# A change to a kernel

A Trainium2 kernel in raw Bass. Each change is traced through the code before it is run; then its result is given, and at the end why.

## The inputs

From the reference program:

~~~python
kernel_name = 'mk_sandwich_d1_jaxref_r8_02bf34'
~~~

The reference program's inputs, by name, type and shape:

~~~text
L0_attn_x: float32 [16, 256, 128]
L0_attn_W_in: float32 [128, 512]
L0_attn_b_in: float32 [512]
L0_attn_conv_w: float32 [256, 1, 4]
L0_attn_conv_b: float32 [256]
L0_attn_W_xp: float32 [256, 32]
L0_attn_b_xp: float32 [32]
L0_attn_W_dt: float32 [256, 256]
L0_attn_b_dt: float32 [256]
L0_attn_A_log: float32 [256, 16]
L0_attn_D_skip: float32 [256]
L0_attn_W_out: float32 [256, 128]
L0_attn_b_out: float32 [128]
L0_attn_alpha: float32 [128]
L0_attn_beta: float32 [128]
L0_ffn_weight: float32 [128, 128]
L0_ffn_bias: float32 [128]
~~~

## The kernel

This version passes the check below. Parts that the changes do not touch are left out, as marked.

~~~python
from contextlib import ExitStack
import concourse.bass as bass
from concourse import mybir
F32 = mybir.dt.float32
BF16 = mybir.dt.bfloat16
I32 = mybir.dt.int32
ALU = mybir.AluOpType
ACT = mybir.ActivationFunctionType
AX_X = mybir.AxisListType.X
P = 128
DM = 128
DI = 256
HALVES = DI // P
DS = 16
TAPS = 4
L = 256
# ... lines 17 to 22 stand in the diff
SG = 2
UNITS = (DS // SG) * PAIR
BANK = 512
EXP_LN_TABLE = 6
SILU_TABLE = 18
LAG_T, LAG_C, LAG_A = 2, 3, 4
LEAD = 3
DECAY_LEAD = 1
DECAYS, DIAGS, STATES, TERMS = 2, 4, 4, 4
DIRECT = (3, 6, 7)
SCALED_G = tuple(g for g in range(DS // SG) if g not in DIRECT)
SCALED_N = PAIR * len(SCALED_G)
ADDS = SCALED_N // PAIR - 1
DIRECTS = 2 * TC * PAIR * len(DIRECT)
LAG_D = 2
LN_EPS = 1e-5
STD_EPS = 1e-6
FP8_MAX = 448.0
EXP_BITS = 0x7F800000
FP8_LEAST = 2.0 ** -6
# ... lines 43 to 53 left out
def due(steps, name, at):
    return [k for k, place in enumerate(steps[name]) if place == at]
class Pair:
    def __init__(self, value, least=None):
        self.v = value
        self.least = value if least is None else least
    def plus(self, k):
        return Pair(self.v + k, self.least + k)
    def after(self, d):
        if isinstance(self.v, int):
            return self.v >= d
        assert self.least >= d
        return True
def nth(pair, per, k):
    return pair.v * per + k
def trailing(pair, par, n, lag, per=UNITS):
    if n >= lag:
        return pair, par, n - lag
    if not pair.after(1):
# ... lines 73 to 78 left out
def build_sandwich(nc, x, W_in, b_in, conv_w, conv_b, W_xp, b_xp, W_dt, b_dt, A_log, D_skip,
                   W_out, b_out, alpha, beta, ffn_w, ffn_b, out):
    ctx = ExitStack()
    with ctx:
# ... lines 83 to 86 left out
        def sem(name):
            return ctx.enter_context(nc.semaphore(name))
        x_all = sb("x_all", [P, (PAIRS + 1) * CH * DM])
        h2T = sb("h2T", [DM, PAIRS * TOK])
# ... lines 91 to 93 left out
        w_out = sb("w_out", [P, HALVES, DM])
        w_ffn = sb("w_ffn", [P, DM])
        w_ffnT = sb("w_ffnT", [P, DM])
# ... lines 97 to 110 left out
        bout_r = sb("bout_r", [P, DM])
        alpha_r = sb("alpha_r", [P, DM])
        beta_r = sb("beta_r", [P, DM])
        fb_r = sb("fb_r", [P, DM])
# ... lines 115 to 122 left out
        xn = sb("xn", [P, 2, CH * DM])
        xnb = sb("xnb", [P, 2, CH * DM])
        xnT = sb("xnT", [DM, PAIR, TAPS - 1 + L])
        pre = sb("pre", [P, HALVES, TOK])
        xc = sb("xc", [P, 2, HALVES, TOK])
        sz = sb("sz", [P, 2, HALVES, TOK])
        dt_v = sb("dt_v", [P, HALVES, TOK])
        dt_e = sb("dt_e", [P, HALVES, TOK])
        delta = sb("delta", [P, 2, HALVES, PAIR, L])
        u = sb("u", [P, HALVES, TOK])
# ... lines 133 to 142 left out
        yv = sb("yv", [P, HALVES, TOK])
        res = sb("res", [P, CH * DM])
        nrm = sb("nrm", [P, CH * DM])
# ... lines 146 to 152 left out
        h2 = sb("h2", [P, CH * DM])
        amax_p = sb("amax_p", [P, PAIRS])
        amax_1 = sb("amax_1", [P, 1])
        wq_amax = sb("wq_amax", [P, 1])
        wq_top = sb("wq_top", [1, 1])
        wq_scale = sb("wq_scale", [P, 4])
        wq_m = sb("wq_m", [P, 3, DM])
        wqT = sb("wqT", [P, DM], BF16)
        x_top = sb("x_top", [1, 1])
        x_scale = sb("x_scale", [P, 8])
        wqT_g = sb("wqT_g", [P, DM], BF16)
        bias_g = sb("bias_g", [P, DM])
        ones_row = sb("ones_row", [1, P])
        xq = sb("xq", [P, 2, TOK], BF16)
        fst = sb("fst", [P, CH, 6])
        fmv = sb("fmv", [P, 2, CH, 2])
        flog = sb("flog", [P, CH])
        frstd = sb("frstd", [P, 2, CH])
        fshift = sb("fshift", [P, 2, CH])
        state_flat = state[:, :, :, :, :].rearrange("p r h s t -> p (r h s t)")
        term_flat = term[:, :, :, :, :].rearrange("p r c s t -> p (r c s t)")
# ... lines 174 to 180 stand in the diff
        bbank = ps("bbank", [P, BANK])
        dve_waited = sem("dve_waited")
        pool_waited = sem("pool_waited")
        x_first = sem("x_first")
        x_second = sem("x_second")
        x_rest = sem("x_rest")
        w_in_loaded = sem("w_in_loaded")
        conv_loaded = sem("conv_loaded")
        tap_loaded = sem("tap_loaded")
        half_low = sem("half_low")
        half_exp = sem("half_exp")
        half_log = sem("half_log")
        half_delta = sem("half_delta")
        half_u = sem("half_u")
        wm_loaded = sem("wm_loaded")
        wr_loaded = sem("wr_loaded")
        wf_loaded = sem("wf_loaded")
        zeroed = sem("zeroed")
        ident_zero = sem("ident_zero")
        ident_ready = sem("ident_ready")
# ... lines 201 to 244 left out
        b_sum = sem("b_sum")
# ... lines 246 to 251 left out
        wq_step = sem("wq_step")
        wq_full = sem("wq_full")
        wq_T = sem("wq_T")
        wq_local = sem("wq_local")
        wq_row = sem("wq_row")
        wq_max = sem("wq_max")
        wq_global = sem("wq_global")
        x_local = sem("x_local")
        x_row = sem("x_row")
        x_max = sem("x_max")
        x_global = sem("x_global")
        xs_step = sem("xs_step")
        t_ready = sem("t_ready")
        m_step = sem("m_step")
        r_ready = sem("r_ready")
        xq_ready = sem("xq_ready")
        f_full = sem("f_full")
        f_stats = sem("f_stats")
        f_mv = sem("f_mv")
        f_log = sem("f_log")
# ... lines 272 to 279 stand in the diff
        XS_STEPS = 10
        B_STEPS = 8
        block = ctx.enter_context(nc.Block())
        first_banks = [drive[:, 0, 0, :], drive[:, 0, 1, :], drive[:, 1, 0, :], drive[:, 1, 1, :],
                       fbank[:, :], bbank[:, :], hT[:, 0, :], drive[:, 0, 0, :], drive[:, 0, 1, :]]
        def is_first(pr):
            return isinstance(pr.v, int) and pr.v == 0
        def is_last(pr):
            return isinstance(pr.v, int) and pr.v == PAIRS - 1
        def front_bank(pr, k):
            if is_first(pr):
                return first_banks[k]
            return bbank[:, :] if k == 8 else fbank[:, :]
        def back_bank(pr, k):
            if is_last(pr):
                return (bbank[:, :], fbank[:, :], drive[:, 0, 0, :], drive[:, 0, 1, :])[k]
            return bbank[:, :]
        def x_bank(early):
# ... lines 298 to 303 stand in the diff
                return None
            return q, (par + d) % 2
        def in_turn(step, groups):
            for g in groups:
                step(Pair(g), g % 2)
        def chunks(t):
            return t.rearrange("p (j d) -> p j d", d=DM)
        def on_chunks(row):
            return row.unsqueeze(1).to_broadcast([P, CH, row.shape[-1]])
        def column(vector):
            return vector.rearrange("(h p) -> p h", p=P)
        def row(vector):
            return vector.rearrange("(a n) -> a n", a=1).to_broadcast([P, vector.shape[0]])
        @block.sync
        def _(sp):
            slow = dict(allow_slow_non_contiguous=True)
            sp.dma_start(x_k[:, 0:CH, :], x_v[:, 0:CH, :]).then_inc(x_first, 16)
            sp.dma_start(w_ffn[:, :], ffn_w).then_inc(wf_loaded, 16)
            sp.dma_start(w_in[:, :], W_in).then_inc(w_in_loaded, 16)
            sp.dma_start(cw_r[:, :, :], conv_w.rearrange("(o d) a k -> o d (a k)", o=1).to_broadcast([P, DI, TAPS])).then_inc(tap_loaded, 16)
            sp.dma_start(cw[:, :, :], conv_w.rearrange("(h p) a k -> p h (a k)", p=P)).then_inc(conv_loaded, 16)
            sp.dma_start(bin_c[:, :], column(b_in), **slow).then_inc(conv_loaded, 16)
            sp.dma_start(cb[:, :], column(conv_b), **slow).then_inc(conv_loaded, 16)
            sp.dma_start(x_k[:, CH:2 * CH, :], x_v[:, CH:2 * CH, :]).then_inc(x_second, 16)
            sp.dma_start(w_dt[:, :, :], W_dt.rearrange("(h p) n -> p h n", p=P)).then_inc(wm_loaded, 16)
            sp.dma_start(bdt[:, :], column(b_dt), **slow).then_inc(wm_loaded, 16)
            sp.dma_start(w_xp[:, :, :], W_xp.rearrange("(h p) n -> p h n", p=P)).then_inc(wm_loaded, 16)
            sp.dma_start(bxp_r[:, :], row(b_xp)).then_inc(wm_loaded, 16)
            sp.dma_start(a_log[:, :, :], A_log.rearrange("(h p) n -> p h n", p=P)).then_inc(wm_loaded, 16)
            sp.dma_start(x_k[:, 2 * CH:PAIRS * CH, :], x_v[:, 2 * CH:, :]).then_inc(x_rest, 16)
            sp.dma_start(dskip[:, :], column(D_skip), **slow).then_inc(wr_loaded, 16)
            sp.dma_start(w_out[:, :, :], W_out.rearrange("(h p) n -> p h n", p=P)).then_inc(wr_loaded, 16)
            sp.dma_start(bout_r[:, :], row(b_out)).then_inc(wr_loaded, 16)
# ... lines 337 to 350 stand in the diff
            pool.memset(minus_half[:, :], -0.5).then_inc(consts_ready, 1)
            pool.memset(half[:, :], 0.5).then_inc(consts_ready, 1)
            pool.memset(ones_row[:, :], 1.0).then_inc(consts_ready, 1)
            pool.memset(x_all[:, PAIRS * TOK:], 0.0).then_inc(consts_ready, 1)
            pool.wait_ge(ident_zero, 1)
            pool.affine_select(out=ident[:, :], in_=ident[:, :], compare_op=ALU.not_equal, fill=1.0, base=0,
                               pattern=[[-1, P]], channel_multiplier=1).then_inc(ident_ready, 1)
            pool.wait_ge(consts_ready, 4)
            def front_root(pr):
                pool.wait_ge(ln1_var, nth(pr, 1, 1))
                if pr.after(1):
                    pool.wait_ge(xn_ready, nth(pr, 1, 0))
                nc.gpsimd.tensor_tensor(rstd1[:, :], var1[:, :], minus_half[:, :], ALU.pow).then_inc(ln1_rstd, 1)
            def front_residual(pr, par):
                pool.wait_ge(xn_ready, nth(pr, 1, 1))
                if pr.after(2):
                    pool.wait_ge(res_ready, nth(pr.plus(-1), 1, 0))
                if not pr.after(1):
                    pool.wait_ge(wr_loaded, 16 * 6)
                nc.gpsimd.tensor_tensor(chunks(xnb[:, par, :]), chunks(xn[:, par, :]), on_chunks(bout_r[:, :]), ALU.add)\
                    .then_inc(xnb_ready, 1)
            def front_u(pr, par):
                pool.wait_ge(delta_ready, nth(pr, 1, 1))
                d = delta[:, par, :, :, :].rearrange("p h b t -> p h (b t)")
                nc.gpsimd.tensor_tensor(u[:, :, :], d, xc[:, par, :, :], ALU.mult).then_inc(u_ready, 1)
            def diag_b(pr, par, n):
# ... lines 377 to 383 left out
                b_cols = Bt[:, par, g, b, :, :].rearrange("p c s -> p (c s)").unsqueeze(2).to_broadcast([P, TC * SG, P])
# ... lines 385 to 387 left out
            def add_terms(pr, par, n):
# ... lines 389 to 396 left out
                if k or pr.after(1):
                    pool.wait_ge(sum_done[b], nth(pr, 16 * ADDS, 16 * k))
                pool.sem_inc(pool_waited, 1)
                pool.dma_start(acc[:, par, b, :, :, :], term[:, j % TERMS, :, :, :], accum_op=ALU.add)\
                    .then_inc(sum_done[b], 16)
            def sum_states(pr, par):
                pool.wait_ge(direct_done, nth(pr, DIRECTS, DIRECTS))
                for b in range(PAIR):
                    total = ysumT[:, TC * b:TC * b + TC, :]
                    pool.wait_ge(sum_done[b], nth(pr, 16 * ADDS, 16 * ADDS))
                    nc.gpsimd.tensor_tensor(total, acc[:, par, b, :, 0, :], acc[:, par, b, :, 1, :], ALU.add).then_inc(ysum_part, 1)
                    pool.wait_ge(ysum_part, nth(pr, PAIR, b + 1))
                    nc.gpsimd.tensor_tensor(total, total, acc_d[:, par, b, :, :], ALU.add).then_inc(ysum_ready, 1)
            def back_gate(pr, par):
                pool.wait_ge(y_ready, nth(pr, 2, 2))
                nc.gpsimd.tensor_tensor(yv[:, :, :], yv[:, :, :], sz[:, par, :, :], ALU.mult).then_inc(gated, 1)
            def back_affine(pr):
                pool.wait_ge(b_normed, nth(pr, 2, 1))
                nc.gpsimd.tensor_tensor(chunks(nrm[:, :]), chunks(nrm[:, :]), on_chunks(alpha_r[:, :]), ALU.mult)\
                    .then_inc(b_affine, 1)
                pool.wait_ge(b_affine, nth(pr, 2, 1))
                nc.gpsimd.tensor_tensor(chunks(nrm[:, :]), chunks(nrm[:, :]), on_chunks(beta_r[:, :]), ALU.add)\
                    .then_inc(b_affine, 1)
            def back_sum(pr):
                pool.wait_ge(b_normed, nth(pr, 2, 2))
                x1 = x_all[:, bass.ds(pr.v * TOK, TOK)]
                nc.gpsimd.tensor_tensor(x1, x1, nrm[:, :], ALU.add).then_inc(b_sum, 1)
# ... lines 424 to 447 left out
            def slot(pr, par, front, back, units=UNITS):
                for n in range(units):
                    if units == UNITS and n + LEAD < units:
                        diag_b(pr, par, n + LEAD)
                    elif front:
# ... lines 453 to 460 left out
            nc.gpsimd.tensor_scalar(b_minus[:, :], bin_c[:, 0:HALVES], -1.0, None, ALU.mult).then_inc(edge_step, 1)
            nc.gpsimd.tensor_copy(cw_upto[:, 0, :], cw[:, :, 0]).then_inc(edge_step, 1)
            for tap in range(1, TAPS):
                pool.wait_ge(edge_step, 1 + tap)
                nc.gpsimd.tensor_tensor(cw_upto[:, tap, :], cw_upto[:, tap - 1, :], cw[:, :, tap], ALU.add).then_inc(edge_step, 1)
            for first in range(TAPS - 1):
                nc.gpsimd.tensor_tensor(edge[:, :, :, first],
                                        cw_upto[:, TAPS - 2 - first, :].unsqueeze(2).to_broadcast([P, HALVES, PAIR]),
                                        b_minus[:, :].unsqueeze(2).to_broadcast([P, HALVES, PAIR]), ALU.mult)\
                    .then_inc(edge_ready, 1)
            pool.wait_ge(edge_step, 1 + TAPS)
            nc.gpsimd.tensor_tensor(in_bias[:, :], cw_upto[:, TAPS - 1, :], bin_c[:, 0:HALVES], ALU.mult).then_inc(edge_ready, 1)
            pool.wait_ge(edge_ready, TAPS)
            nc.gpsimd.tensor_tensor(in_bias[:, :], in_bias[:, :], cb[:, :], ALU.add).then_inc(edge_ready, 1)
            front_root(Pair(1))
            for n in range(LEAD):
                diag_b(Pair(0), 0, n)
            front_residual(Pair(0), 0)
            slot(Pair(0), 0, True, False)
            with pool.Fori(0, (PAIRS - 2) // 2) as i:
                for k in range(2):
                    slot(Pair(i * 2 + (1 + k), 1 + k), 1 - k, True, True)
            slot(Pair(PAIRS - 1), 1, False, True)
            slot(Pair(PAIRS), 0, False, False, LAG_A)
            for k in range(3):
                back_root(Pair(PAIRS - 1), k)
            def round_up(grp, par):
# ... lines 488 to 505 stand in the diff
            def front_xnT(pr, early=False):
                act.wait_ge(xnT_full, nth(pr, 1, 1))
                nc.scalar.activation(xnT[:, :, TAPS - 1:], x_bank(early).rearrange("p (b t) -> p b t", b=PAIR), ACT.Copy)\
                    .then_inc(xnT_ready, 1)
            def normalize(dst, src, shift, scale):
                for j in range(CH):
                    last = nc.scalar.activation(dst(j), src(j), ACT.Identity, bias=shift[:, j:j + 1], scale=scale[:, j:j + 1])
                return last
            def part(t):
                return lambda j: t[:, DM * j:DM * j + DM]
            def tokens(pr):
                return lambda j: x_all[:, bass.ds(pr.v * TOK + DM * j, DM)]
            def front_norm(pr, par):
                act.wait_ge(ln1_shift, nth(pr, 1, 1))
                if pr.after(2):
                    act.wait_ge(xnb_ready, nth(pr.plus(-1), 1, 0))
                normalize(part(xn[:, par, :]), tokens(pr), shift1, rstd1).then_inc(xn_ready, 1)
            def back_norms(pr, k):
                act.wait_ge(b_shift, nth(pr, 3, k + 1))
                if k == 0:
                    normalize(part(nrm), part(res), bshift, bscale).then_inc(b_normed, 1)
                elif k == 1:
# ... lines 528 to 530 left out
            def front_xin(pr, h):
                act.wait_ge(front_full, nth(pr, 9, 1 + h))
                if pr.after(1):
# ... lines 534 to 536 left out
            def front_silu_x(pr, par):
                act.wait_ge(xin_ready, nth(pr, 2, 2))
                if pr.after(2):
# ... lines 540 to 542 left out
            def front_silu_z(pr, par, h):
                act.wait_ge(front_full, nth(pr, 9, 3 + h))
                if pr.after(2):
# ... lines 546 to 567 left out
            def exp_decay(pr, par, m):
# ... lines 569 to 574 left out
                for s in range(SG):
                    last = nc.scalar.activation(decay[:, g % DECAYS, h, :, s, 1:], delta[:, par, h, :, 1:],
                                                ACT.Exp, scale=a_neg[:, h, SG * g + s:SG * g + s + 1])
                last.then_inc(decay_ready, 1)
            def scale_c(pr, par, n, c):
# ... lines 580 to 592 left out
                for s in range(SG):
                    into = acc[:, par, b, c, s, :] if j < PAIR else term[:, j % TERMS, c, s, :]
                    last = nc.scalar.activation(into, hT[:, c, DI * s:DI * s + DI], ACT.Copy,
                                                scale=Ct[:, par, TC * b + c, SG * g + s:SG * g + s + 1])
                last.then_inc(term_ready, 1)
            def back_h2T(pr):
                act.wait_ge(back_full, nth(pr, 4, 4))
                nc.scalar.activation(h2T[:, bass.ds(pr.v * TOK, TOK)], back_bank(pr, 3), ACT.Copy).then_inc(h2T_ready, 1)
# ... lines 601 to 631 left out
            def slot(pr, par, front, back, units=UNITS):
                for n in range(units):
# ... lines 634 to 637 left out
                    elif front:
# ... lines 639 to 668 left out
                nc.scalar.activation(dt_e[:, h, :], dt_e[:, h, :], ACT.Ln, bias=1.0).then_inc((half_log, sp_log)[h], 1)
            act.wait_ge(a_neg_ready, 1)
            exp_decay(Pair(0), 0, 0)
            front_uT(Pair(0), 0, 0)
            for m in range(1, max(HALVES, DECAY_LEAD)):
                exp_decay(Pair(0), 0, m)
            front_xnT(Pair(1), early=True)
            slot(Pair(0), 0, True, False)
            with act.Fori(0, (PAIRS - 2) // 2) as i:
                for k in range(2):
                    slot(Pair(i * 2 + (1 + k), 1 + k), 1 - k, True, True)
            slot(Pair(PAIRS - 1), 1, False, True)
            slot(Pair(PAIRS), 0, False, False, LAG_C)
            for k in range(3):
                back_norms(Pair(PAIRS - 1), k)
            def scale_x(grp, par):
                act.wait_ge(h2T_ready, nth(grp, 1, 1))
                if grp.after(2):
                    act.wait_ge(r_ready, grp.v - 1)
                nc.scalar.activation(tq[:, par, :], h2T[:, bass.ds(grp.v * TOK, TOK)], ACT.Copy,
# ... lines 689 to 699 stand in the diff
            def last_root(grp, par):
                if grp.v == 0:
                    act.wait_ge(xs_step, XS_STEPS)
                act.wait_ge(f_mv, nth(grp, 1, 1))
                nc.scalar.activation(flog[:, :], fmv[:, par, :, 1], ACT.Ln, bias=x_scale[:, 7:8]).then_inc(f_log, 1)
                act.wait_ge(f_log, nth(grp, 1, 1))
                nc.scalar.activation(frstd[:, par, :], flog[:, :], ACT.Exp, scale=-0.5).then_inc(f_rstd, 1)
            def tail(grp, par):
                old, new = other(grp, par, -2), other(grp, par, 2)
                if old:
                    last_root(*old)
                if new:
                    scale_x(*new)
                if old:
                    last_norm(*old)
            act.wait_ge(xs_step, 3)
            in_turn(tail, range(-2, PAIRS + 2))
        @block.tensor
        def _(pe):
            front_read = [(xin_ready, 2, 1), (xin_ready, 2, 2), (sz_ready, 2, 1), (sz_ready, 2, 2),
                          (dt_ready, 2, 1), (dt_ready, 2, 2), (bc_ready, 3, 3), (uT_ready, 2, 1), (uT_ready, 2, 2)]
            back_read = [(y_ready, 2, 1), (y_ready, 2, 2), (res_ready, 1, 1), (h2T_ready, 1, 1)]
            def bank_free(reads, pr, k):
                if reads is front_read and is_first(pr) or reads is back_read and is_last(pr):
# ... lines 724 to 727 left out
            def front_transpose(pr, par, free=None, early=False):
# ... lines 729 to 731 left out
                for j in range(CH):
                    last = nc.tensor.transpose(x_bank(early)[:, P * j:P * j + P], xn[:, par, DM * j:DM * j + DM], ident[:, :])
                last.then_inc(xnT_full, 1)
            def front_in(pr, k):
                if k == 0:
                    pe.wait_ge(xnT_ready, nth(pr, 1, 1))
                    if pr.after(1):
# ... lines 739 to 751 left out
            def front_dt(pr, par, m):
                if m == 0:
                    pe.wait_ge(xc_ready, nth(pr, 1, 1))
                if m == 0 and pr.after(1):
                    pe.wait_ge(xnT_ready, nth(pr, 1, 2))
                bank_free(front_read, pr, 4 + m)
                for h in range(HALVES):
                    last = nc.tensor.matmul(front_bank(pr, 4 + m), w_dt[:, h, P * m:P * m + P], xc[:, par, h, :],
                                            start=(h == 0), stop=(h == HALVES - 1))
                last.then_inc(front_full, 1)
            def front_bc(pr, par):
                bank_free(front_read, pr, 6)
                for j in range(CH):
                    for h in range(HALVES):
                        last = nc.tensor.matmul(front_bank(pr, 6)[:, 2 * DS * j:2 * DS * (j + 1)], xc[:, par, h, P * j:P * j + P],
                                                w_xp[:, h, :], start=(h == 0), stop=(h == HALVES - 1))
                last.then_inc(front_full, 1)
            def front_ut(pr, k):
# ... lines 770 to 773 left out
                elif pr.after(2):
                    pe.wait_ge(res_ready, nth(pr.plus(-2), 1, 1))
                dst = front_bank(pr, 7 + k)
                for jj in range(2):
                    j = 2 * k + jj
                    for h in range(HALVES):
                        last = nc.tensor.transpose(dst[:, DI * jj + P * h:DI * jj + P * h + P],
                                                   u[:, h, P * j:P * j + P], ident[:, :])
                last.then_inc(front_full, 1)
            def drive_unit(pr, par, n):
# ... lines 784 to 788 left out
                for h in range(HALVES):
# ... lines 790 to 792 left out
                    for c in range(TC):
                        last = nc.tensor.matmul(dst[:, :, P * c:P * c + P], uT[:, par, TC * b + c, P * h:P * h + P],
                                                diag[:, n % DIAGS, c, :, :], start=True, stop=True)
                    last.then_inc(drive_ready, 1)
            def transpose_states(pr, par, n, c):
# ... lines 798 to 805 left out
                for s in range(SG):
                    for h in range(HALVES):
                        last = nc.tensor.transpose(hT[:, c, DI * s + P * h:DI * s + P * h + P],
                                                   state[:, n % STATES, h, s, P * c:P * c + P], ident[:, :])
                last.then_inc(hT_ready, 1)
            def back_y(pr, h):
# ... lines 812 to 814 left out
                for j in range(CH):
                    last = nc.tensor.transpose(back_bank(pr, h)[:, P * j:P * j + P], ysumT[:, j, P * h:P * h + P], ident[:, :])
                last.then_inc(back_full, 1)
            def back_out(pr):
                pe.wait_ge(gated, nth(pr, 1, 1))
                bank_free(back_read, pr, 2)
                for j in range(CH):
                    for h in range(HALVES):
                        last = nc.tensor.matmul(back_bank(pr, 2)[:, DM * j:DM * j + DM], yv[:, h, P * j:P * j + P],
                                                w_out[:, h, :], start=(h == 0), stop=(h == HALVES - 1))
                last.then_inc(back_full, 1)
            def back_transpose(pr, uT_next=True):
# ... lines 827 to 830 left out
                for j in range(CH):
                    last = nc.tensor.transpose(back_bank(pr, 3)[:, P * j:P * j + P], h2[:, DM * j:DM * j + DM], ident[:, :])
                last.then_inc(back_full, 1)
# ... lines 834 to 863 left out
            def amax_row(bank, column, local, row_ready):
                pe.wait_ge(local, 1)
                nc.tensor.transpose(bank[0:1, 0:P], column[:, :], ident[:, :]).then_inc(row_ready, 1)
            def amax_to_all(bank, top, top_ready, spread):
                pe.wait_ge(top_ready, 1)
                nc.tensor.transpose(bank[:, P:P + 1], top[:, :].to_broadcast([1, P]), ident[0:1, 0:1]).then_inc(spread, 1)
            def keep_warm(bank, count):
                for _ in range(count):
                    nc.tensor.transpose(bank[:, 0:P], ident[:, :], ident[:, :])
# ... lines 873 to 887 left out
            for h in range(HALVES):
                pe.wait_ge(xin_ready, 1 + h)
                for m in range(HALVES):
                    last = nc.tensor.matmul(front_bank(Pair(0), 4 + m), w_dt[:, h, P * m:P * m + P], xc[:, 0, h, :],
                                            start=(h == 0), stop=(h == HALVES - 1))
                    if h == HALVES - 1:
                        last.then_inc(front_full, 1)
# ... lines 895 to 898 left out
            for h in range(HALVES):
                pe.wait_ge((half_u, u_ready)[h], 1)
                for k in range(2):
                    for jj in range(2):
                        j = 2 * k + jj
                        last = nc.tensor.transpose(front_bank(Pair(0), 7 + k)[:, DI * jj + P * h:DI * jj + P * h + P],
                                                   u[:, h, P * j:P * j + P], ident[:, :])
                    if h == HALVES - 1:
                        last.then_inc(front_full, 1)
            slot(Pair(0), 0, True, False)
            with pe.Fori(0, (PAIRS - 2) // 2) as i:
                for k in range(2):
                    slot(Pair(i * 2 + (1 + k), 1 + k), 1 - k, True, True)
            slot(Pair(PAIRS - 1), 1, False, True)
            slot(Pair(PAIRS), 0, False, False, LAG_T)
            last_pair = Pair(PAIRS - 1)
            keep_warm(drive[:, 1, 1, :], 28)
            pe.wait_ge(h2T_ready, PAIRS - 1)
            for h in range(HALVES):
                back_y(last_pair, h)
            keep_warm(drive[:, 1, 1, :], 12)
            back_out(last_pair)
            back_transpose(last_pair, False)
            amax_row(hT[:, 1, :], amax_1, x_local, x_row)
            amax_to_all(hT[:, 1, :], x_top, x_max, x_global)
            def tail(grp, par):
                if grp.v == 0:
# ... lines 926 to 937 stand in the diff
        def _(dve):
            def front_stats(pr):
                for j in range(CH):
                    nc.vector.bn_stats(st[:, j, :], x_all[:, bass.ds(pr.v * TOK + DM * j, DM)]).then_inc(ln1_stats, 1)
                dve.wait_ge(ln1_stats, nth(pr, CH, CH))
                dve.sem_inc(dve_waited, 1)
                for j in range(CH):
                    nc.vector.bn_aggr(mv[:, j, :], st[:, j, :]).then_inc(ln1_mv, 1)
                dve.wait_ge(ln1_mv, nth(pr, CH, CH))
                nc.vector.tensor_scalar(var1[:, :], mv[:, :, 1], LN_EPS, None, ALU.add).then_inc(ln1_var, 1)
            def front_shift(pr):
                dve.wait_ge(ln1_rstd, nth(pr, 1, 1))
                nc.vector.scalar_tensor_tensor(out=shift1[:, :], in0=mv[:, :, 0], scalar=-1.0, in1=rstd1[:, :],
                                               op0=ALU.mult, op1=ALU.mult).then_inc(ln1_shift, 1)
            def front_low(pr):
                dve.wait_ge(dt_ready, nth(pr, 2, 2))
                nc.vector.tensor_scalar(dt_e[:, :, :], dt_v[:, :, :], SOFTPLUS_LINEAR, None, ALU.min)\
                    .then_inc(dt_low, 1)
            def front_bc(pr, par):
                dve.wait_ge(front_full, nth(pr, 9, 7))
                bc = front_bank(pr, 6)[:, 0:CH * 2 * DS].rearrange("p (b c n) -> p b c n", b=PAIR, c=TC)
                bias = bxp_r[:, 0:DS].rearrange("p (g s) -> p g s", s=SG).unsqueeze(1).to_broadcast([P, TC, DS // SG, SG])
                for b in range(PAIR):
                    nc.vector.tensor_tensor(Bt[:, par, :, b, :, :].rearrange("p g c s -> p c g s"),
                                            bc[:, b, :, 0:DS].rearrange("p c (g s) -> p c g s", s=SG), bias, ALU.add)\
                        .then_inc(bc_ready, 1)
                nc.vector.tensor_tensor(Ct[:, par, :, :], bc[:, :, :, DS:].rearrange("p b c n -> p (b c) n"),
                                        on_chunks(bxp_r[:, DS:]), ALU.add).then_inc(bc_ready, 1)
# ... lines 966 to 969 left out
            def scan_half(pr, par, n, h):
# ... lines 971 to 977 left out
                nc.vector.tensor_tensor_scan(state[:, n % STATES, h, :, :].rearrange("p s t -> p (s t)"),
                                             decay[:, g % DECAYS, h, b, :, :].rearrange("p s t -> p (s t)"),
                                             drive[:, n % 2, h, :], 0.0, ALU.mult, ALU.add).then_inc(scan_done, 1)
            def add_direct(pr, par, n):
# ... lines 982 to 985 left out
                if j == 0 and pr.after(1):
                    dve.wait_ge(ysum_ready, nth(pr.plus(-1), PAIR, 0))
                for s in range(SG):
                    for c in range(TC):
                        a = acc_d[:, par, b, c, :]
                        src = hT[:, c, DI * s:DI * s + DI]
# ... lines 992 to 994 left out
                        if j < PAIR and s == 0:
                            nc.vector.tensor_scalar(a, src, by, None, ALU.mult).then_inc(direct_done, 1)
                        else:
                            dve.wait_ge(direct_done, nth(pr, DIRECTS, directs(j, 0, c) if s else directs(j - PAIR, SG - 1, c)))
                            nc.vector.scalar_tensor_tensor(out=a, in0=src, scalar=by, in1=a, op0=ALU.mult, op1=ALU.add)\
                                .then_inc(direct_done, 1)
            def back_y(pr, par, h):
                dve.wait_ge(back_full, nth(pr, 4, h + 1))
                nc.vector.scalar_tensor_tensor(out=yv[:, h, :], in0=xc[:, par, h, :], scalar=dskip[:, h:h + 1],
                                               in1=back_bank(pr, h), op0=ALU.mult, op1=ALU.add).then_inc(y_ready, 1)
            def back_gate(pr, par):
                dve.wait_ge(y_ready, nth(pr, 2, 2))
                nc.vector.tensor_tensor(yv[:, :, :], yv[:, :, :], sz[:, par, :, :], ALU.mult).then_inc(gated, 1)
            def b_wait(pr, k):
                dve.wait_ge(b_step, nth(pr, B_STEPS, k))
            def stats_of(pr, src, k):
                for j in range(CH):
                    last = nc.vector.bn_stats(bst[:, j, :], src(j))
                last.then_inc(b_step, 1)
                b_wait(pr, k + 1)
                dve.sem_inc(dve_waited, 1)
                for j in range(CH):
                    last = nc.vector.bn_aggr(bmv[:, j, :], bst[:, j, :])
                last.then_inc(b_step, 1)
                b_wait(pr, k + 2)
            def shift_by(scale):
                nc.vector.scalar_tensor_tensor(out=bshift[:, :], in0=bmv[:, :, 0], scalar=-1.0, in1=scale[:, :],
                                               op0=ALU.mult, op1=ALU.mult).then_inc(b_shift, 1)
            def part(t):
                return lambda j: t[:, DM * j:DM * j + DM]
            def back_res(pr, par):
                dve.wait_ge(back_full, nth(pr, 4, 3))
                dve.wait_ge(xnb_ready, nth(pr, 1, 1))
                nc.vector.tensor_tensor(res[:, :], back_bank(pr, 2), xnb[:, par, :], ALU.add).then_inc(res_ready, 1)
            def back_spread(pr, par):
                dve.wait_ge(res_ready, nth(pr, 1, 1))
                stats_of(pr, part(res), 0)
                nc.vector.tensor_scalar(bvar[:, :], bmv[:, :, 1], DM / (DM - 1.0), None, ALU.mult).then_inc(b_var, 1)
            def back_block_scale(pr, par):
                dve.wait_ge(b_root, nth(pr, 3, 1))
                nc.vector.tensor_scalar(bstd2[:, :], bstd[:, :], STD_EPS, None, ALU.add).then_inc(b_step, 1)
# ... lines 1036 to 1039 left out
            def back_block_affine(pr, par):
                if is_last(pr):
                    dve.wait_ge(b_normed, nth(pr, 2, 1))
                    nc.vector.tensor_tensor(chunks(nrm[:, :]), chunks(nrm[:, :]), on_chunks(alpha_r[:, :]), ALU.mult)\
                        .then_inc(b_affine, 1)
                    dve.wait_ge(b_affine, nth(pr, 2, 1))
                    nc.vector.tensor_tensor(chunks(nrm[:, :]), chunks(nrm[:, :]), on_chunks(beta_r[:, :]), ALU.add)\
# ... lines 1047 to 1049 left out
                nc.vector.tensor_scalar(bvar[:, :], bmv[:, :, 1], LN_EPS, None, ALU.add).then_inc(b_var, 1)
# ... lines 1051 to 1053 left out
            def back_sum(pr, par):
                if is_last(pr):
                    dve.wait_ge(b_normed, nth(pr, 2, 2))
                    x1 = x_all[:, bass.ds(pr.v * TOK, TOK)]
                    nc.vector.tensor_tensor(x1, x1, nrm[:, :], ALU.add).then_inc(b_sum, 1)
                dve.wait_ge(b_sum, nth(pr, 1, 1))
                dve.sem_inc(dve_waited, 1)
                stats_of(pr, lambda j: x_all[:, bass.ds(pr.v * TOK + DM * j, DM)], 6)
                nc.vector.tensor_scalar(bvar[:, :], bmv[:, :, 1], LN_EPS, None, ALU.add).then_inc(b_var, 1)
# ... lines 1063 to 1067 left out
            def back_amax(pr):
                dve.wait_ge(h2_ready, nth(pr, 1, 1))
                nc.vector.tensor_reduce(amax_p[:, bass.ds(pr.v, 1)], h2[:, :], AX_X, ALU.max,
                                        apply_absolute_value=True).then_inc(amax_ready, 1)
            def back_h2T(pr):
                dve.wait_ge(back_full, nth(pr, 4, 4))
                nc.vector.tensor_copy(h2T[:, bass.ds(pr.v * TOK, TOK)], back_bank(pr, 3)).then_inc(h2T_ready, 1)
# ... lines 1075 to 1103 left out
            def fp8_scale(amax, dst, s, k):
# ... lines 1105 to 1108 left out
                nc.vector.tensor_scalar(dst[:, 1:2], dst[:, 2:3], FP8_MAX, None, ALU.mult).then_inc(s, 1)
# ... lines 1110 to 1124 left out
            for tap in range(TAPS):
                nc.vector.tensor_tensor(w_tap[:, tap, :], w_in[:, 0:DI], cw_r[:, :, tap], ALU.mult).then_inc(taps_ready, 1)
# ... lines 1127 to 1131 left out
            nc.vector.tensor_scalar(t, w_ffnT[:, :], wq_scale[:, 1:2], None, ALU.mult).then_inc(wq_step, 1)
# ... lines 1133 to 1135 left out
            nc.vector.tensor_scalar(m, m, FP8_LEAST, ROUND_AT, ALU.max, ALU.mult).then_inc(wq_step, 1)
            dve.wait_ge(wq_step, 6)
            nc.vector.tensor_tensor(r, t, m, ALU.add).then_inc(wq_step, 1)
# ... lines 1139 to 1144 left out
            nc.vector.tensor_scalar(dt_v[:, 1, :], front_bank(Pair(0), 5), bdt[:, 1:2], None, ALU.add).then_inc(dt_ready, 1)
# ... lines 1146 to 1150 left out
            nc.vector.tensor_scalar(a_neg[:, :, :], a_exp[:, :, :], -1.0, None, ALU.mult).then_inc(a_neg_ready, 1)
            front_bc(Pair(0), 0)
            d = delta[:, 0, :, :, :].rearrange("p h b t -> p h (b t)")
            for h in range(HALVES):
# ... lines 1155 to 1158 left out
                nc.vector.tensor_tensor(u[:, h, :], d[:, h, :], xc[:, 0, h, :], ALU.mult).then_inc((half_u, u_ready)[h], 1)
# ... lines 1160 to 1165 left out
            with dve.Fori(0, (PAIRS - 2) // 2) as i:
                for k in range(2):
                    slot(Pair(i * 2 + (1 + k), 1 + k), 1 - k, True, True)
            slot(Pair(PAIRS - 1), 1, False, True)
            last_pair = Pair(PAIRS - 1)
# ... lines 1171 to 1173 left out
            for b in range(PAIR):
                total = ysumT[:, TC * b:TC * b + TC, :]
                dve.wait_ge(sum_done[b], nth(last_pair, 16 * ADDS, 16 * ADDS))
                nc.vector.tensor_tensor(total, acc[:, 1, b, :, 0, :], acc[:, 1, b, :, 1, :], ALU.add).then_inc(ysum_part, 1)
                dve.wait_ge(ysum_part, nth(last_pair, PAIR, b + 1))
                nc.vector.tensor_tensor(total, total, acc_d[:, 1, b, :, :], ALU.add).then_inc(ysum_ready, 1)
# ... lines 1180 to 1185 left out
            dve.wait_ge(amax_ready, PAIRS)
            nc.vector.tensor_reduce(amax_1[:, :], amax_p[:, :], AX_X, ALU.max).then_inc(x_local, 1)
            dve.wait_ge(x_row, 1)
            nc.vector.tensor_reduce(x_top[:, :], hT[0:1, 1, 0:P], AX_X, ALU.max).then_inc(x_max, 1)
            back_h2T(last_pair)
            dve.wait_ge(x_global, 1)
            fp8_scale(hT[:, 1, P:P + 1], x_scale, xs_step, 0)
            def to_units():
                inverse, g, s_, sg, eps = (x_scale[:, k:k + 1] for k in range(3, 8))
                nc.vector.tensor_scalar(inverse, x_scale[:, 0:1], wq_scale[:, 0:1], 1.0 / FP8_MAX ** 2,
                                        ALU.mult, ALU.mult).then_inc(xs_step, 1)
# ... lines 1197 to 1201 left out
                nc.vector.tensor_scalar(sg, g, s_, None, ALU.mult).then_inc(xs_step, 1)
                nc.vector.tensor_scalar(wqT_g[:, :], wqT[:, :], g, None, ALU.mult).then_inc(xs_step, 1)
                dve.wait_ge(xs_step, 8)
                nc.vector.tensor_scalar(bias_g[:, :], fb_r[:, :], sg, None, ALU.mult).then_inc(xs_step, 1)
                nc.vector.tensor_scalar(eps, sg, sg, LN_EPS, ALU.mult, ALU.mult).then_inc(xs_step, 1)
            def round_at(grp, par):
                dve.wait_ge(t_ready, nth(grp, 1, 1))
                nc.vector.tensor_scalar(mq[:, par, :].bitcast(I32), tq[:, par, :].bitcast(I32), EXP_BITS, None,
                                        ALU.bitwise_and).then_inc(m_step, 1)
                dve.wait_ge(m_step, nth(grp, 2, 1))
                nc.vector.tensor_scalar(mq[:, par, :], mq[:, par, :], FP8_LEAST, ROUND_AT, ALU.max, ALU.mult)\
                    .then_inc(m_step, 1)
            def rounded(grp, par):
                dve.wait_ge(r_ready, nth(grp, 1, 1))
                if grp.after(2):
                    dve.wait_ge(f_full, grp.v - 1)
                nc.vector.tensor_tensor(xq[:, par, :], rq[:, par, :], mq[:, par, :], ALU.subtract).then_inc(xq_ready, 1)
            def last_stats(grp, par):
                dve.wait_ge(f_full, nth(grp, 1, 1))
# ... lines 1221 to 1227 stand in the diff
                for j in range(CH):
                    last = nc.vector.bn_aggr(fmv[:, par, j, :], fst[:, j, :])
                last.then_inc(f_mv, 1)
            def shift(grp, par):
                dve.wait_ge(f_rstd, nth(grp, 1, 1))
                nc.vector.scalar_tensor_tensor(out=fshift[:, par, :], in0=fmv[:, par, :, 0], scalar=-1.0,
                                               in1=frstd[:, par, :], op0=ALU.mult, op1=ALU.mult).then_inc(f_shift, 1)
            def tail(grp, par):
                this, new = other(grp, par, 0), other(grp, par, 1)
                if this:
                    rounded(*this)
                if new:
                    round_at(*new)
                if other(grp, par, -2):
                    shift(*other(grp, par, -2))
                if other(grp, par, -1):
                    last_stats(*other(grp, par, -1))
# ... lines 1245 to 1250 stand in the diff
_OUTS = [((BATCH, L, DM), 'float32')]
def kernel(**inputs):
    import numpy as _np
    import concourse.bacc as _bacc
    from concourse import mybir as _mybir
    from concourse.bass_utils import run_bass_kernel_spmd as _run
    nc = _bacc.Bacc("TRN2", target_bir_lowering=False, num_devices=1)
    arrays, args = {}, []
    for name in _INS:
        a = _np.ascontiguousarray(inputs[name])
        arrays[f"in_{name}_dram"] = a
        args.append(nc.dram_tensor(f"in_{name}_dram", a.shape, _mybir.dt.from_np(a.dtype), kind="ExternalInput").ap())
    for i, (shape, dtype) in enumerate(_OUTS):
        dt = _mybir.dt.from_np(_np.dtype(dtype))
        args.append(nc.dram_tensor(f"out_{i}_dram", shape, dt, kind="ExternalOutput").ap())
    build_sandwich(nc, *args)
    r = _run(nc, [arrays], core_ids=[0])
    return r.results[0]["out_0_dram"]
~~~

## The check

Each version is built for the chip and then run in the instruction-level simulator with its race detector on. The run must end, and the outputs must be finite and agree with the reference within bounds. A version can fail by a data race, a semaphore race, a deadlock, NaN or inf, wrong values, a read of memory that it has not written, or a refusal by the build. The simulator fills memory that was never written with NaN and refuses most reads of bytes that still belong to an earlier tile.

## Change 1, to the kernel above

~~~diff
--- before.py
+++ after.py
@@ -17,6 +17,8 @@
 BATCH = 16
 PAIR = 2
 PAIRS = BATCH // PAIR
+FN = 4
+ADDED = PAIRS - 2
 TC = L // P
 CH = PAIR * TC
 TOK = PAIR * L
@@ -174,7 +176,7 @@
         tq, mq, rq = (state_flat[:, 2 * TOK * k:2 * TOK * (k + 1)].rearrange("p (r n) -> p r n", r=2)
                           for k in range(3))
         cw_r = state_flat[:, 0:DI * TAPS].rearrange("p (d k) -> p d k", k=TAPS)
-        fn = term_flat[:, 0:4 * TOK].rearrange("p (r n) -> p r n", r=4)
+        fn = term_flat[:, 0:FN * TOK].rearrange("p (r n) -> p r n", r=FN)
         drive = ps("drive", [P, 2, HALVES, SG * L])
         hT = ps("hT", [P, TC, SG * DI])
         fbank = ps("fbank", [P, BANK])
@@ -272,8 +274,12 @@
         f_rstd = sem("f_rstd")
         f_shift = sem("f_shift")
         f_norm = sem("f_norm")
-        x1_stored = sem("x1_stored")
-        stored = [sem("added_%d" % k) for k in range(4)]
+        f_sum = sem("f_sum")
+        f_sum_early = sem("f_sum_early")
+        f_sum_late = sem("f_sum_late")
+        f_late = sem("f_late")
+        added = [sem("added_%d" % k) for k in range(FN)]
+        stored = sem("stored")
         x_v = x.rearrange("b l d -> (b l) d").rearrange("(k p) d -> p k d", p=P)
         out_v = out.rearrange("b l d -> (b l) d").rearrange("(k p) d -> p k d", p=P)
         x_k = x_all[:, :].rearrange("p (k d) -> p k d", d=DM)
@@ -298,6 +304,10 @@
             return hT[:, 1, :] if early else fbank[:, :]
         def f_bank(g):
             return drive[:, g // 2 % 2, g % 2, :]
+        def f_chunk(g, j):
+            if g == PAIRS - 1 and j >= CH // 2:
+                return hT[:, 0, DM * (j - CH // 2):DM * (j - CH // 2) + DM]
+            return f_bank(g)[:, DM * j:DM * j + DM]
         def other(grp, par, d):
             q = grp.plus(d)
             if isinstance(q.v, int) and not 0 <= q.v < PAIRS:
@@ -337,14 +347,17 @@
             sp.dma_start(alpha_r[:, :], row(alpha)).then_inc(wr_loaded, 16)
             sp.dma_start(beta_r[:, :], row(beta)).then_inc(wr_loaded, 16)
             sp.dma_start(fb_r[:, :], row(ffn_b)).then_inc(wr_loaded, 16)
-            with sp.Fori(0, PAIRS // 2) as i:
-                for par in range(2):
-                    pr = Pair(i * 2 + par, par)
-                    sp.wait_ge(b_sum, nth(pr, 1, 1))
-                    sp.dma_start(out_v[:, bass.ds(pr.v * CH, CH), :], x_k[:, bass.ds(pr.v * CH, CH), :]).then_inc(x1_stored, 16)
-            sp.wait_ge(x1_stored, 16 * PAIRS)
-            for k in range(4):
-                sp.wait_ge(stored[k], 16 * PAIRS // 4)
+            for g in range(PAIRS - 1):
+                if g < ADDED:
+                    sp.wait_ge(added[g % FN], 16 * (g // FN + 1))
+                else:
+                    sp.wait_ge(f_sum, 1)
+                sp.dma_start(out_v[:, CH * g:CH * g + CH, :], x_k[:, CH * g:CH * g + CH, :]).then_inc(stored, 16)
+            for k, part_done in enumerate((f_sum_late, f_sum_early)):
+                first = CH * (PAIRS - 1) + CH // 2 * (1 - k)
+                sp.wait_ge(part_done, 1)
+                sp.dma_start(out_v[:, first:first + CH // 2, :], x_k[:, first:first + CH // 2, :]).then_inc(stored, 16)
+            sp.wait_ge(stored, 16 * (PAIRS + 1))
         @block.gpsimd
         def _(pool):
             pool.memset(ident[:, :], 0.0).then_inc(ident_zero, 1)
@@ -488,18 +501,22 @@
                 pool.wait_ge(t_ready, nth(grp, 1, 1))
                 pool.wait_ge(m_step, nth(grp, 2, 2))
                 nc.gpsimd.tensor_tensor(rq[:, par, :], tq[:, par, :], mq[:, par, :], ALU.add).then_inc(r_ready, 1)
-            def add_to_out(grp, par):
+            def add_to_x(grp, par):
                 pool.wait_ge(f_norm, nth(grp, 1, 1))
-                pool.dma_start(out_v[:, CH * grp.v:CH * grp.v + CH, :], chunks(fn[:, grp.v % 4, :]), accum_op=ALU.add)\
-                    .then_inc(stored[grp.v % 4], 16)
+                x_g = x_all[:, TOK * grp.v:TOK * grp.v + TOK]
+                if grp.v < ADDED:
+                    pool.dma_start(x_g, fn[:, grp.v % FN, :], accum_op=ALU.add).then_inc(added[grp.v % FN], 16)
+                elif grp.v == ADDED:
+                    nc.gpsimd.tensor_tensor(x_g, x_g, fn[:, grp.v % FN, :], ALU.add).then_inc(f_sum, 1)
+                else:
+                    half_g = x_all[:, TOK * grp.v:TOK * grp.v + TOK // 2]
+                    nc.gpsimd.tensor_tensor(half_g, half_g, fn[:, grp.v % FN, 0:TOK // 2], ALU.add).then_inc(f_sum_early, 1)
             def tail(grp, par):
                 old, new = other(grp, par, -3), other(grp, par, 1)
                 if new:
                     round_up(*new)
                 if old:
-                    if old[0].v == 0:
-                        pool.wait_ge(x1_stored, 16 * PAIRS)
-                    add_to_out(*old)
+                    add_to_x(*old)
             in_turn(tail, range(-1, PAIRS + 3))
         @block.scalar
         def _(act):
@@ -689,11 +706,11 @@
                                      scale=x_scale[:, 1:2]).then_inc(t_ready, 1)
             def last_norm(grp, par):
                 act.wait_ge(f_shift, nth(grp, 1, 1))
-                if grp.after(4):
-                    act.wait_ge(stored[grp.v % 4], 16 * (grp.v // 4))
-                for j in range(CH):
-                    last = nc.scalar.activation(fn[:, grp.v % 4, DM * j:DM * j + DM],
-                                                f_bank(grp.v)[:, DM * j:DM * j + DM],
+                if grp.after(FN):
+                    act.wait_ge(added[grp.v % FN], 16 * (grp.v // FN))
+                for j in range(CH // 2 if is_last(grp) else CH):
+                    last = nc.scalar.activation(fn[:, grp.v % FN, DM * j:DM * j + DM],
+                                                f_chunk(grp.v, j),
                                                 ACT.Identity, bias=fshift[:, par, j:j + 1],
                                                 scale=frstd[:, par, j:j + 1])
                 last.then_inc(f_norm, 1)
@@ -926,12 +943,16 @@
                     pe.wait_ge(xs_step, XS_STEPS)
                 if grp.after(4):
                     pe.wait_ge(f_norm, grp.v - 3)
-                nc.tensor.matmul(f_bank(grp.v).rearrange("p (j d) -> p j d", d=DM), ones_row[:, :],
-                                 bias_g[0:1, :].unsqueeze(1).to_broadcast([1, CH, DM]), start=True, stop=False)
+                parts = 2 if is_last(grp) else 1
+                for k in range(parts):
+                    bank = hT[:, 0, :] if k else f_bank(grp.v)
+                    nc.tensor.matmul(bank[:, 0:TOK // parts].rearrange("p (j d) -> p j d", d=DM), ones_row[:, :],
+                                     bias_g[0:1, :].unsqueeze(1).to_broadcast([1, CH // parts, DM]), start=True, stop=False)
                 pe.wait_ge(xq_ready, nth(grp, 1, 1))
                 for j in range(CH):
-                    last = nc.tensor.matmul(f_bank(grp.v)[:, DM * j:DM * j + DM], xq[:, par, P * j:P * j + P],
-                                            wqT_g[:, :], start=False, stop=(j == CH - 1))
+                    last = nc.tensor.matmul(f_chunk(grp.v, j), xq[:, par, P * j:P * j + P],
+                                            wqT_g[:, :], start=False,
+                                            stop=(j == CH - 1 or is_last(grp) and j == CH // 2 - 1))
                 last.then_inc(f_full, 1)
             in_turn(tail, range(PAIRS))
         @block.vector
@@ -1221,7 +1242,7 @@
                 if grp.after(2):
                     dve.wait_ge(f_norm, grp.v - 1)
                 for j in range(CH):
-                    last = nc.vector.bn_stats(fst[:, j, :], f_bank(grp.v)[:, DM * j:DM * j + DM])
+                    last = nc.vector.bn_stats(fst[:, j, :], f_chunk(grp.v, j))
                 last.then_inc(f_stats, 1)
                 dve.wait_ge(f_stats, nth(grp, 1, 1))
                 dve.sem_inc(dve_waited, 1)
@@ -1245,6 +1266,17 @@
             tail(Pair(-1), 1)
             to_units()
             in_turn(tail, range(PAIRS + 2))
+            last_par, buf = (PAIRS - 1) % 2, (PAIRS - 1) % FN
+            late = fn[:, buf, TOK // 2:]
+            dve.wait_ge(f_shift, PAIRS)
+            dve.wait_ge(added[buf], 16 * ((PAIRS - 1) // FN))
+            for j in range(CH // 2, CH):
+                nc.vector.tensor_scalar(fn[:, buf, DM * j:DM * j + DM], f_chunk(PAIRS - 1, j),
+                                        frstd[:, last_par, j:j + 1], fshift[:, last_par, j:j + 1], ALU.mult, ALU.add)\
+                    .then_inc(f_late, 1)
+            dve.wait_ge(f_late, CH // 2)
+            x_late = x_all[:, PAIRS * TOK - TOK // 2:PAIRS * TOK]
+            nc.vector.tensor_tensor(x_late, x_late, late, ALU.add).then_inc(f_sum_late, 1)
 _INS = ['L0_attn_x', 'L0_attn_W_in', 'L0_attn_b_in', 'L0_attn_conv_w', 'L0_attn_conv_b', 'L0_attn_W_xp',
         'L0_attn_b_xp', 'L0_attn_W_dt', 'L0_attn_b_dt', 'L0_attn_A_log', 'L0_attn_D_skip', 'L0_attn_W_out',
         'L0_attn_b_out', 'L0_attn_alpha', 'L0_attn_beta', 'L0_ffn_weight', 'L0_ffn_bias']
~~~

### Trace

1. The hunks in order.
 - Constants: FN = 4, ADDED = PAIRS - 2 = 6.
 - `fn` view: the same 4 × 512 floats, with the literal 4 renamed FN.
 - Semaphores: `x1_stored` and the list `stored` go; `f_sum`, `f_sum_early`, `f_sum_late`, `f_late`, `added[0..3]` and a single `stored` come.
 - `f_chunk`: group 7's chunks 2 and 3 move to `hT[:, 0, 0:256]`.
 - Sync: the early x1 stores go; seven group stores and two half stores come.
 - GpSimd: the accumulate targets `x_all` for groups 0-5; a tensor_tensor serves group 6 and the first half of group 7.
 - ScalarE `last_norm`: waits on `added`; does only two chunks for group 7.
 - TensorE tail: two bias matmuls and two banks for group 7.
 - VectorE: `last_stats` reads `f_chunk`, and an epilogue normalizes and adds group 7's second half.

2. Sizes. PAIRS = 8, TC = 2, CH = 4, TOK = 512 and DM = 128, so CH*DM = TOK. `hT` is [128, 2, 512] fp32, so `hT[:, 0, :]` is one full 2 KiB bank. `x_all` holds 9 groups of 512; group 7 is columns 3584:4096 and `x_late` is 3840:4096, which is chunks 2 and 3. No SBUF or PSUM tensor is added. Net semaphores are nine new for five old; the full list is partly left out, but the chip has 256 and four more is small.

3. Counts on `added`. Groups 0..5 issue DMAs on `added[g % 4]`: indices 0 and 1 reach 32, and indices 2 and 3 reach 16. Sync waits 16 for g = 0..3 and 32 for g = 4, 5. ScalarE waits `16 * (grp.v // FN)` = 16 for groups 4..7, on indices 0..3. VectorE waits `added[3]` at 16 * (7 // 4) = 16. All are reachable.
 Can two DMAs in flight mix counts on `added[0]`? Group 4's DMA waits `f_norm` >= 5, and `last_norm(4)` first waits `added[0]` >= 16, so group 0's DMA has landed before group 4's is issued. Index 1 works the same way with groups 1 and 5. Closed.

4. Sync stores. `stored` gets 16 from each of 7 + 2 DMAs = 144, and the final wait is 16 * 9 = 144, with no intermediate wait. The half stores: k = 0 pairs `f_sum_late` with first = 28 + 2 = 30; k = 1 pairs `f_sum_early` with first = 28. VectorE's late half is chunks 30 and 31, GpSimd's early half 28 and 29. The pairing is right, and every row of `out` is written once.

5. Does the accumulate into `x_all` overtake readers of x1? Group g's x1 is written at `b_sum`, read by VectorE's `bn_stats` and by the normalization that yields h2. The first `add_to_x` waits `f_norm` >= 1. That comes from `last_norm(0)`, behind `f_shift`, behind `f_full`, and PE's tail at group 0 waits `xs_step` = XS_STEPS. VectorE raises `xs_step` only after `dve.wait_ge(amax_ready, PAIRS)`, and each amax follows `h2_ready` for its pair. All x1 readers are therefore done for all eight groups, the last pair included. The body of the h2 normalization is left out, but `back_amax` reads its output after `h2_ready`. Removing the early stores also removes the only DMA reader that needed `x1_stored`, and its two waiters disappear with it. Closed.

6. Legality of the accumulate DMA. Source `fn[:, k, :]` and destination `x_g` are both [128, 512] fp32 in SBUF, issued from GpSimd. The Trainium skill's DMA page ties accumulate to SWDGE, which this is, and warns that nothing holds the destination bytes against another access. Group g's bytes have no other access until Sync's wait on the full count. `add_terms` uses the same SBUF-to-SBUF form. Legal.

7. TensorE on group 7. It waits `f_norm` >= 4, so group 3's bank `drive[:, 1, 1, :]`, the bank of group 7 too, is free. Bias matmul k = 0 writes its columns 0:256; k = 1 writes `hT[:, 0, 0:256]`; moving shape [1, 2, 128] matches. Each has start=True in its own bank, so by the PSUM page neither clears the other's bits. Chunks 0, 1 and 2, 3 then accumulate with start=False on set bits, and stop falls on j = 1 and j = 3.
 Is `hT[:, 0, :]` free? Its readers are `scale_c` on ScalarE and `add_direct` on VectorE. ScalarE's term writes feed the accumulate DMAs or `acc`, and VectorE waits `sum_done` for the last pair before the ysum sums. `add_direct` precedes those on VectorE, and the `acc_d` sums depend on it. `xs_step` follows them, and PE waits `xs_step`. The amax transposes use `hT[:, 1, :]`, another bank. Closed.

8. `last_stats(7)` waits `f_full` >= 8, raised by the last matmul j = 3; PE completes matmuls in order, so both banks are full. Group 7's `last_norm` does j = 0, 1 only, from `drive[:, 1, 1, :]`, and raises `f_norm` to 8. The VectorE epilogue reads only `hT[:, 0, :]` meanwhile. No bank is shared by the two engines.

9. Epilogue operands. `shift(7)` runs in the tail at group 9, the last trip of range(10), so `f_shift` reaches 8, and `dve.wait_ge(f_shift, PAIRS)` gives the read-after-write wait. `frstd[:, 1, :]` was awaited through `f_rstd` in `shift`. The tensor_scalar has one PSUM input, two fp32 [P, 1] scalars and an SBUF output: x * frstd + fshift, the same affine as ScalarE's scale and bias. Its output `fn[:, 3, 256:]` was last read by group 3's DMA, awaited by `added[3]` >= 16. ScalarE writes only `fn[:, 3, 0:256]`. `f_late` reaches 2 and is awaited before the add. All start at partition 0, so no quadrant mismatch arises.

10. GpSimd sums. Group 6 reads `fn[:, 2, :]` after `f_norm` >= 7; group 7 reads `fn[:, 3, 0:256]` after `f_norm` >= 8. `x_late` and `half_g` are disjoint. The loop range(-1, 11) reaches add_to_x(7) at group 10. No PSUM operand appears.

11. Deadlock? `last_norm(4)` in ScalarE's trip 6 needs `added[0]`, hence add_to_x(0) in GpSimd's trip 3, which follows `round_up(4)`. That needs `scale_x(4)` from ScalarE's trip 2 and VectorE's `round_at(4)` from its trip 3. `last_norm(7)` needs add_to_x(3), in GpSimd's trip 6 after `round_up(7)`, fed by ScalarE's trip 5. Each of these dependencies points to an earlier ScalarE trip than the waiter's. VectorE's epilogue waits nothing that depends on it; only Sync waits `f_sum_late`. No cycle.

12. The riskiest new access is the write into `hT[:, 0, :]` for group 7, closed by `pe.wait_ge(xs_step, XS_STEPS)`; next is the in-place accumulate into `x_all`, closed by the `f_norm` wait. The residual doubt lies in left-out lines. The forecast is a pass.

Verdict before the run: it passes the check (chance of passing: 90 in 100).

### Result

The version passed the check.

## Why change 1 passed

A near version failed with a data race:

~~~text
PsumBankConflict: PSUM bank conflict (core 0): DVE READ(drive) and the earlier Activation READ(drive) both use PSUM bank 3, partitions 0-31, and nothing orders them: the earlier instruction is Activation instruction #865 and engine DVE is only synchronized with Activation instructions through #864.
Prior Instruction I-1896 : ACT Activation wait:S[added_3]>=16 out=[dt.float32@term_set+1536:[[4096, 128], [1, 128]]] in=[dt.float32@drive_set+1536:[[2048, 128], [1, 128]], dt.float32@fshift_set+4:[[8, 128], [1, 1]], dt.float32@frstd_set+4:[[8, 128], [1, 1]], 0] func=ActivationFunctionType.Identity 
[cut]
~~~

From that version to this one:

~~~diff
--- before.py
+++ after.py
@@ -305,4 +305,8 @@
         def f_bank(g):
             return drive[:, g // 2 % 2, g % 2, :]
+        def f_chunk(g, j):
+            if g == PAIRS - 1 and j >= CH // 2:
+                return hT[:, 0, DM * (j - CH // 2):DM * (j - CH // 2) + DM]
+            return f_bank(g)[:, DM * j:DM * j + DM]
         def other(grp, par, d):
             q = grp.plus(d)
@@ -707,5 +711,5 @@
                 for j in range(CH // 2 if is_last(grp) else CH):
                     last = nc.scalar.activation(fn[:, grp.v % FN, DM * j:DM * j + DM],
-                                                f_bank(grp.v)[:, DM * j:DM * j + DM],
+                                                f_chunk(grp.v, j),
                                                 ACT.Identity, bias=fshift[:, par, j:j + 1],
                                                 scale=frstd[:, par, j:j + 1])
@@ -940,10 +944,14 @@
                 if grp.after(4):
                     pe.wait_ge(f_norm, grp.v - 3)
-                nc.tensor.matmul(f_bank(grp.v).rearrange("p (j d) -> p j d", d=DM), ones_row[:, :],
-                                 bias_g[0:1, :].unsqueeze(1).to_broadcast([1, CH, DM]), start=True, stop=False)
+                parts = 2 if is_last(grp) else 1
+                for k in range(parts):
+                    bank = hT[:, 0, :] if k else f_bank(grp.v)
+                    nc.tensor.matmul(bank[:, 0:TOK // parts].rearrange("p (j d) -> p j d", d=DM), ones_row[:, :],
+                                     bias_g[0:1, :].unsqueeze(1).to_broadcast([1, CH // parts, DM]), start=True, stop=False)
                 pe.wait_ge(xq_ready, nth(grp, 1, 1))
                 for j in range(CH):
-                    last = nc.tensor.matmul(f_bank(grp.v)[:, DM * j:DM * j + DM], xq[:, par, P * j:P * j + P],
-                                            wqT_g[:, :], start=False, stop=(j == CH - 1))
+                    last = nc.tensor.matmul(f_chunk(grp.v, j), xq[:, par, P * j:P * j + P],
+                                            wqT_g[:, :], start=False,
+                                            stop=(j == CH - 1 or is_last(grp) and j == CH // 2 - 1))
                 last.then_inc(f_full, 1)
             in_turn(tail, range(PAIRS))
@@ -1235,5 +1243,5 @@
                     dve.wait_ge(f_norm, grp.v - 1)
                 for j in range(CH):
-                    last = nc.vector.bn_stats(fst[:, j, :], f_bank(grp.v)[:, DM * j:DM * j + DM])
+                    last = nc.vector.bn_stats(fst[:, j, :], f_chunk(grp.v, j))
                 last.then_inc(f_stats, 1)
                 dve.wait_ge(f_stats, nth(grp, 1, 1))
@@ -1264,5 +1272,5 @@
             dve.wait_ge(added[buf], 16 * ((PAIRS - 1) // FN))
             for j in range(CH // 2, CH):
-                nc.vector.tensor_scalar(fn[:, buf, DM * j:DM * j + DM], f_bank(PAIRS - 1)[:, DM * j:DM * j + DM],
+                nc.vector.tensor_scalar(fn[:, buf, DM * j:DM * j + DM], f_chunk(PAIRS - 1, j),
                                         frstd[:, last_par, j:j + 1], fshift[:, last_par, j:j + 1], ALU.mult, ALU.add)\
                     .then_inc(f_late, 1)
~~~

The easiest place to break is group 7's split evacuation. ScalarE normalizes chunks 0 and 1 in `last_norm`, while the new VectorE epilogue normalizes chunks 2 and 3. Nothing orders these two against each other: both come after `f_shift` reaches 8, and the epilogue never waits `f_norm` at 8.

The rule is on the Trainium skill's PSUM page: two engines may not access one bank × quadrant at once, reads against reads and disjoint columns included. The message enforces the same rule.

In the near version both halves lay in `f_bank(PAIRS - 1)`, which is `drive[:, 1, 1, :]`, the bank the message calls 3. I-1896 is ScalarE's chunk-0 read of it (`in` at `drive_set+1536`, wait on `added_3`). The DVE read is cut from the message; it is likely the epilogue's `tensor_scalar`, since `bn_stats` of group 7 precedes `f_shift`.

Here `f_chunk` sends chunks 2 and 3 to `hT[:, 0, :]`, and TensorE, `bn_stats` and the epilogue all use it, so the engines read different banks. The second bank gets its own bias matmul with `start=True`. `pe.wait_ge(xs_step, XS_STEPS)` puts that write behind VectorE's final sums, and so behind the scan phase's use of `hT[:, 0, :]`.

The trace in hindsight. The forecast was right. Step 8 decided it: ScalarE reads `drive[:, 1, 1, :]`, the epilogue reads `hT[:, 0, :]`, and the near run shows the fault that this separation removes. Step 12 ranked the write into `hT[:, 0, :]` above it.

Step 7 is false where it says of that bank "Its readers are `scale_c` on ScalarE and `add_direct` on VectorE": `first_banks[6]` is `hT[:, 0, :]`, so VectorE's `front_bc(Pair(0), 0)` reads it too. That read is earlier on VectorE than the `xs_step` counts that PE waits for, so the conclusion stands.

Steps 5 and 7 rested partly on left-out lines: the h2 normalization, the slot order and the waits of `scale_c` and `add_direct`. The pass settles those doubts for the simulator; a chip was not run.

To carry over. When the evacuation of one PSUM result is split between ScalarE and VectorE, check that the two parts lie in different banks (or quadrants) or that a wait orders the engines; disjoint columns and read-only access are not enough.
